# A change to a kernel

A Trainium2 kernel in raw Bass. Each change is traced through the code before it is run; then its result is given, and at the end why.

## The inputs

From the reference program:

~~~python
kernel_name = 'mk_seq_preln_d2_jaxref_r8_393f93'
~~~

The reference program's inputs, by name, type and shape:

~~~text
L0_attn_x: float32 [16, 512, 128]
L0_attn_w_dw: float32 [128, 3]
L0_attn_w_pw: float32 [128, 128]
L0_attn_w_qkv: float32 [384, 128]
L0_attn_w_o: float32 [128, 128]
L0_attn_w_gate: float32 [128, 128]
L0_attn_b_gate: float32 [128]
L0_attn_ln_g: float32 [128]
L0_attn_ln_b: float32 [128]
L0_attn_w_moe_gate: float32 [4, 128]
L0_attn_w1: float32 [4, 512, 128]
L0_attn_b1: float32 [4, 512]
L0_attn_w2: float32 [4, 128, 512]
L0_attn_b2: float32 [4, 128]
L0_ffn_gate_w: float32 [8, 128]
L0_ffn_expert_w1: float32 [8, 128, 256]
L0_ffn_expert_w2: float32 [8, 256, 128]
L0_ffn_ln_gamma: float32 [128]
L0_ffn_ln_beta: float32 [128]
L1_attn_Wq: float32 [128, 128]
L1_attn_Wk: float32 [128, 128]
L1_attn_Wv: float32 [128, 128]
L1_ffn_wr: float32 [128, 8]
L1_ffn_br: float32 [8]
L1_ffn_w1: float32 [8, 128, 512]
L1_ffn_b1: float32 [8, 512]
L1_ffn_w2: float32 [8, 512, 128]
L1_ffn_b2: float32 [8, 128]
~~~

## The kernel

This version passes the check below. Parts that the changes do not touch are left out, as marked.

~~~python
from contextlib import ExitStack
from dataclasses import dataclass
import numpy as np
import concourse.bass as bass
from concourse import mybir
F32 = mybir.dt.float32
F32R = mybir.dt.float32r
BF16 = mybir.dt.bfloat16
I32 = mybir.dt.int32
U32 = mybir.dt.uint32
ALU = mybir.AluOpType
ACT = mybir.ActivationFunctionType
AX = mybir.AxisListType
P = 128
BATCHES = 16
SEQ = 512
CT = SEQ // P
TOKENS = BATCHES * SEQ
TILES = TOKENS // P
HEADS, HD = 16, 8
MOE = 4
MOE_CHUNKS = 512 // P
EXPERTS = 8
LN_EPS = 1e-5
ROW = (132, 260)
COL_TV = 128
COL_X, COL_ID = 128, 257
SLOT = 256
REGION = TOKENS + SLOT
NSLOT = 40
DEPTH = 8
# ... lines 32 to 42 left out
WCOLS = {}
# ... lines 44 to 53 left out
NW = _columns()
CCOLS = {}
def _const_columns():
    at = 0
    for name, n in [("ident", P), ("cos", SEQ), ("sin", SEQ), ("tri", P), ("block", P),
                    ("heads", HEADS), ("before", P), ("ids", TILES), ("iota", EXPERTS),
# ... lines 60 to 62 left out
    return at
NCONST = _const_columns()
# ... lines 65 to 71 stand in the diff
    with ExitStack() as ctx:
        def sb(name, shape, dt=F32):
            return ctx.enter_context(nc.sbuf_tensor(name, shape, dt))
        X = sb("X", [P, TILES, P])
        W = sb("W", [P, NW])
        C = sb("C", [P, NCONST])
        before = sb("before", [P, P], BF16)
        ones = sb("ones", [P, P], BF16)
        minus_half = sb("minus_half", [P, CT])
        eps = sb("eps", [P, CT])
        scratch = sb("scratch", [P, 2])
# ... lines 83 to 87 left out
        PS = ctx.enter_context(nc.psum_tensor("PS", [P, 8, 512], F32))
        def w(name):
            a, b = WCOLS[name]
            return W[:, a:b]
        def c(name):
            a, b = CCOLS[name]
            return C[:, a:b]
        scattered = [[ctx.enter_context(nc.semaphore(f"scattered{layer}_{u}")) for u in range(2)] for layer in range(2)]
        stored = [[ctx.enter_context(nc.semaphore(f"stored{layer}_{u}")) for u in range(DEPTH)] for layer in range(2)]
        shared = dict(nc=nc, X=X, w=w, c=c, PS=PS, before=before, ones=ones,
                      minus_half=minus_half, eps=eps, scratch=scratch)
        slots = dict(slot_row=slot_row, slot_expert=slot_expert, where=where)
        with ExitStack() as front, ExitStack() as sems:
            H = front.enter_context(nc.sbuf_tensor("H", [P, TOKENS], F32))
# ... lines 102 to 109 stand in the diff
            routed(0, sems=sems, rows=rows_dram[0], weights=wr0, dest=mid_dram, stored=stored[0], **slots, **shared)
            softmax_attention(sems=sems, mid=mid_dram, rows=rows_dram[1], scattered=scattered[1], **slots, **shared)
            routed(1, sems=sems, rows=rows_dram[1], weights=wr1, dest=out, stored=stored[1], **slots, **shared)
def clear_semaphores(nc):
    nc.all_engine_barrier(sem_only=True)
    used = sorted(nc.released_uncleared_semaphores)
    nc.gpsimd.sem_clear(range(used[0], used[-1] + 1))
    nc.all_engine_barrier(sem_only=True)
def after_previous(eng, sem, b, per=1):
    if not (isinstance(b, int) and b == 0):
        eng.wait_ge(sem, b * per)
# ... lines 121 to 128 stand in the diff
        def sem(name):
            return sems.enter_context(nc.semaphore("a_" + name))
        st = sb("st", [P, CT, 6])
# ... lines 132 to 138 stand in the diff
        x1T = sb("x1T", [P, 2, SEQ])
        delta = sb("delta", [P, 2, SEQ])
# ... lines 141 to 145 left out
        vm = sb("vm", [P, 2, CT, 4, P])
# ... lines 147 to 152 left out
        state = sb("state", [P, CT - 1, P])
        den = sb("den", [P, 2, CT * HEADS])
# ... lines 155 to 162 stand in the diff
        scale2 = sb("scale2", [P, 2, CT])
        sb2 = sb("sb2", [P, 2, SEQ])
# ... lines 165 to 193 stand in the diff
        block = ctx.enter_context(nc.Block(no_gpsimd_drain=True))
        ident = c("ident")
        COPIES = 16 * 8
        def diagonal(t, u, tile):
            base = t[:, u, tile, 0, 0:1]
            ap = [list(base.ap[0]), [P + HD, 4], [4 * HD, 4], [1, HD]]
            return bass.AP(tensor=base.tensor, offset=base.offset, ap=ap)
# ... lines 201 to 210 stand in the diff
            steps(None, 0, 0, None, None, None)
            steps(None, 1, 1, 0, None, None)
# ... lines 213 to 216 left out
            with eng.Fori(0, (BATCHES - 6) // 2) as i:
# ... lines 218 to 220 left out
            steps(BATCHES - 2, 0, None, BATCHES - 1, BATCHES - 3, BATCHES - 4)
            steps(BATCHES - 1, 1, None, None, BATCHES - 2, BATCHES - 3)
            steps(None, 0, None, None, BATCHES - 1, BATCHES - 2)
        @block.sync
# ... lines 225 to 243 stand in the diff
                    for j in range(4):
                        for o in range(2):
                            to = 32 * j + HD // 2 * o
                            sp.dma_start(dst[to:to + HD // 2, u, :, :],
# ... lines 248 to 262 stand in the diff
            sp.wait_ge(x_in, 16 * BATCHES)
# ... lines 264 to 292 stand in the diff
                nc.gpsimd.tensor_tensor(x2c[:, :], x2c[:, :], sb2[:, 0, :], ALU.mult).then_inc(scaled, 1)
            def shift_z(b):
                pool.wait_ge(scaled, b + 1)
                nc.gpsimd.tensor_tensor(x2c[:, :], x2c[:, :], sb2[:, 1, :], ALU.add).then_inc(z_ready, 1)
            def mask_last(b, t):
                pool.wait_ge(raw_ready, 4 * b + t + 1)
# ... lines 299 to 304 stand in the diff
                    pool.wait_ge(gate_psum, c_ + 1)
                nc.gpsimd.tensor_tensor(delta[:, 1 - u, 1:], x1T[:, 1 - u, 1:], x1T[:, 1 - u, 0:SEQ - 1],
                                        ALU.subtract).then_inc(delta_ready, 1)
            def sum_rotated(f, n):
                pool.wait_ge(qk_read, 2 * f + n + 1)
                nc.gpsimd.tensor_tensor(rot[:, n, 0, :], rot[:, n, 0, :], rot[:, n, 1, :], ALU.add).then_inc(rot_summed, 1)
            def weigh_keys(f, u):
                pool.wait_ge(kp_ready, f + 1)
                after_previous(pool, den_psum, f)
# ... lines 314 to 320 stand in the diff
                    sum_rotated(f, 1)
                if b is not None:
# ... lines 323 to 338 stand in the diff
                    weigh_keys(f, u)
                if b is not None:
                    mask_last(b, 3)
            stages(pool, steps)
# ... lines 343 to 362 stand in the diff
            def values(b, u):
                pe.wait_ge(qk_read, 2 * b + 2)
                for t in range(CT):
                    mm = nc.tensor.matmul(PS[:, 0, t * P:(t + 1) * P], x1T[:, u, t * P:(t + 1) * P],
# ... lines 367 to 400 left out
            def weigh(b, u, t):
# ... lines 402 to 407 left out
                for j in range(4):
# ... lines 409 to 412 left out
                    for g in range(4):
                        mm = nc.tensor.matmul(PS[32 * g:32 * g + 32, 5, t * P:(t + 1) * P],
                                              vm[:, u, t, j, 32 * g:32 * g + 32],
# ... lines 416 to 418 left out
            def denominators(b):
                pe.wait_ge(prod_ready, b + 1)
                pe.wait_ge(state_ready, 3 * b + 1)
                for t in range(CT):
# ... lines 423 to 435 stand in the diff
                pe.wait_ge(attn_ready, b + 1)
                pe.wait_ge(th_ready, b + 1)
                nc.tensor.matmul(PS[:, 7, :], w("o"), attn[:, :], start=True, stop=True).then_inc(wo_psum, 1)
            def turn_x2(b):
                pe.wait_ge(x2_step, 2 * b + 2)
                for t in range(CT):
                    tokens = x2T[:, t * P:(t + 1) * P] if final(b) else x2T[:, :].rearrange("d (p t) -> d t p", t=CT)[:, t, :]
                    mm = nc.tensor.transpose(PS[:, 7, t * P:(t + 1) * P], tokens, ident)
                mm.then_inc(x2_psum, 1)
            def turn_z(b):
                pe.wait_ge(zn_ready, 1)
# ... lines 447 to 457 stand in the diff
                mm.then_inc(lg_psum, 1)
            def steps(b, u, n, f, c_, e_):
# ... lines 460 to 469 left out
                if b is not None:
                    update_state(b, u, 0)
# ... lines 472 to 497 stand in the diff
                    project(n, u, "k", 1)
# ... lines 499 to 520 stand in the diff
                nc.scalar.activation(x2c[:, :], x2T[:, :], ACT.Copy).then_inc(x2_copied, 1)
            def spread_scale2_out(b):
                act.wait_ge(shift2_ready, b + 1)
                after_previous(act, sb2_in, b, 16)
                act.dma_start(z_dram.rearrange("s (p t) -> p s t", p=P), scale2[:, :, :]).then_inc(scale2_out, 16)
            def spread_scale2_in(b):
                act.wait_ge(scale2_out, 16 * b + 16)
                after_previous(act, z_ready, b)
                act.dma_start(sb2[:, :, :], z_dram.unsqueeze(0).to_broadcast([P, 2, SEQ])).then_inc(sb2_in, 16)
            def normalise_last():
                act.wait_ge(shift2_ready, BATCHES)
                act.wait_ge(lg_psum, BATCHES - 1)
                for t in range(CT):
                    ins = nc.scalar.activation(z[:, t, :], PS[:, 7, t * P:(t + 1) * P], ACT.Identity,
                                               bias=scale2[:, 1, t:t + 1], scale=scale2[:, 0, t:t + 1])
                ins.then_inc(zn_ready, 1)
            def copy_v(b, u):
# ... lines 538 to 541 left out
                for t in range(CT):
                    src = PS[:, 0, t * P:(t + 1) * P].rearrange("p (g j m) -> p j g m", j=4, m=HD)
                    ins = nc.scalar.activation(diagonal(vm, u, t), src, ACT.Copy)
# ... lines 545 to 549 left out
            def raw_scores(b, t):
# ... lines 551 to 555 left out
                nc.scalar.activation(am[:, 3, :], PS[:, 4, :], ACT.Copy).then_inc(raw_ready, 1)
            def copy_k(b):
                act.wait_ge(kT_psum, b + 1)
                nc.scalar.activation(ktok[:, :, :].rearrange("p c d -> p (c d)"), PS[:, 6, P:CT * P],
                                     ACT.Copy).then_inc(ktok_ready, 1)
# ... lines 561 to 567 stand in the diff
                act.dma_start(den_dram.rearrange("h t p -> (h t) p"), denT[CT * HEADS:, :]).then_inc(den_out, 16)
            def spread_den_in(b):
                act.wait_ge(den_out, 16 * b + 16)
                after_previous(act, wo_psum, b)
                src = den_dram.rearrange("h t p -> h (t p)").unsqueeze(1).to_broadcast([HEADS, HD, SEQ])
# ... lines 573 to 578 stand in the diff
                after_previous(act, lg_psum, b)
                nc.scalar.activation(h[:, :], x2c[:, :], ACT.Identity, bias=w("ln_b"), scale=w("ln_g"))
                nc.scalar.activation(columns(H, b), x2c[:, :], ACT.Identity, bias=w("ln_b"), scale=w("ln_g")).then_inc(H_ready, 1)
            def scale_last():
                act.wait_ge(zT_psum, 1)
                nc.scalar.activation(h[:, :], PS[:, 7, :], ACT.Identity, bias=w("ln_b"), scale=w("ln_g"))
                nc.scalar.activation(columns(H, BATCHES - 1), PS[:, 7, :], ACT.Identity, bias=w("ln_b"),
                                     scale=w("ln_g")).then_inc(H_ready, 1)
# ... lines 587 to 591 left out
            def steps(b, u, n, f, c_, e_):
# ... lines 593 to 597 left out
                    exps(f, 0)
                if b is not None:
# ... lines 600 to 622 stand in the diff
                    raw_scores(b, 3)
                if e_ is not None:
                    copy_logits(e_, c_)
                if final(c_):
                    normalise_last()
                    scale_last()
                    copy_logits(c_, None)
# ... lines 630 to 654 stand in the diff
                for t in range(CT):
                    ins = nc.vector.bn_aggr(mv[:, t, :], st[:, t, :])
                ins.then_inc(ln1_stats, 1)
            def rotate(b, n):
                after_previous(dve, phi_ready, b, 2)
                dve.wait_ge(qk_psum, 2 * b + n + 1)
                nc.vector.tensor_tensor(rot[:, n, 0, :], PS[:, 1 - n, :], c("cos"), ALU.mult)
                for o in range(2):
                    at, to = slice(64 * o, 64 * o + 64), slice(64 - 64 * o, 128 - 64 * o)
                    ins = nc.vector.tensor_tensor(rot[to, n, 1, :], PS[at, 1 - n, :], c("sin")[at], ALU.mult)
# ... lines 665 to 677 left out
                nc.vector.tensor_tensor(state[:, t, :], PS[:, 6, 0:P], c("block"), ALU.mult).then_inc(state_ready, 1)
# ... lines 679 to 684 left out
            def mask_scores(b, t):
                for j in range(3):
# ... lines 687 to 691 left out
                    nc.vector.tensor_tensor(am[:, j, :].rearrange("p (g q) -> p g q", g=4),
                                            PS[:, 1 + j, :].rearrange("p (g q) -> p g q", g=4),
                                            c("tri").unsqueeze(1).to_broadcast([P, 4, P]), ALU.mult).then_inc(am_ready, 1)
            def divide(b):
                dve.wait_ge(am_used, 16 * b + 16)
                dve.wait_ge(rdT_in, 16 * b + 16)
                nc.vector.tensor_tensor(attn[:, :], PS[:, 5, :], rdT[:, :], ALU.mult).then_inc(attn_ready, 1)
            def close(b):
# ... lines 700 to 706 stand in the diff
                nc.vector.tensor_tensor(x2T[:, :], x2T[:, :], x1c[:, :], ALU.add).then_inc(x2_step, 1)
            def stats2(b):
                dve.wait_ge(x2_psum, b + 1)
                after_previous(dve, shift2_ready, b)
                for t in range(CT):
                    nc.vector.bn_stats(st2[:, t, :], PS[:, 7, t * P:(t + 1) * P]).then_inc(ln2, 1)
                wait_apart(dve, nc, ln2, CT * b + CT, scratch)
                for t in range(CT):
                    ins = nc.vector.bn_aggr(mv2[:, t, :], st2[:, t, :])
                ins.then_inc(ln2_stats, 1)
            def residual2(b):
# ... lines 718 to 728 stand in the diff
                    divide(c_)
# ... lines 730 to 750 left out
                if f is not None:
# ... lines 752 to 757 stand in the diff
        def sb(name, shape, dt=F32):
            return ctx.enter_context(nc.sbuf_tensor("m_" + name, shape, dt))
        def sem(name):
            return sems.enter_context(nc.semaphore("m_" + name))
# ... lines 762 to 767 left out
        carrier = sb("carrier", [P, CT])
# ... lines 769 to 786 left out
        block = ctx.enter_context(nc.Block(no_gpsimd_drain=True))
        ident = c("ident")
# ... lines 789 to 831 left out
        def _(sp):
            for q in range(MOE):
                sp.dma_start(raw2[:, q * SEQ:(q + 1) * SEQ], w2t[:, q * SEQ:(q + 1) * SEQ]).then_inc(w2_in[q], 16)
            sp.wait_ge(gT_ready, 1)
            sp.dma_start(gates_dram.rearrange("(h e) t p -> (e t) h p", h=2), gT[:, :, :]).then_inc(gates_out, 16)
            sp.wait_ge(gates_out, 16)
            def one(b, v, p, r, tp, tr):
                if b is not None:
                    if isinstance(b, int) and b == 1:
                        sp.wait_ge(w_split, 2 * MOE)
                    if not isinstance(b, int) or b >= 2:
                        sp.wait_ge(oe_ready, MOE * (b + (-1)))
                    src = gates_dram[:, bass.ds(b * CT, CT), :].rearrange("e t p -> e (t p)").unsqueeze(0)
                    sp.dma_start(gb[v][:, :, :], src.to_broadcast([P, MOE, SEQ])).then_inc(gb_in[v], 16)
            over_batches(sp, one)
            routing.sp_padding(sp)
        @block.gpsimd
        def _(pool):
            routing.pool_begin(pool)
            def sums(b, e, v):
                acc = oe[:, total_of(v), :]
                if e == 1:
                    pool.wait_ge(oe_ready, MOE * b + 1)
                    nc.gpsimd.tensor_tensor(carrier[:, :], minus_half[:, :], minus_half[:, :], ALU.mult).then_inc(carried, 1)
                    nc.gpsimd.tensor_tensor(acc, acc, XT[:, bass.ds(b * SEQ, SEQ)], ALU.add).then_inc(with_x, 1)
                    pool.wait_ge(with_x, b + 1)
                pool.wait_ge(oe_ready, MOE * b + e + 1)
                if e > 1:
                    pool.wait_ge(summed, 3 * b + e - 1)
                nc.gpsimd.tensor_tensor(acc, acc, oe[:, e, :], ALU.add).then_inc(summed, 1)
            def one(b, v, p, r, tp, tr):
                if p is not None:
                    sums(p, 2, 1 - v)
                    sums(p, 3, 1 - v)
                route(routing.pool_inverse_deviation, pool, p, 1 - v, tp)
                if b is not None:
                    sums(b, 1, v)
                route(routing.pool_scatter, pool, r, v, tr)
            over_batches(pool, one)
            routing.pool_end(pool)
# ... lines 872 to 1062 left out
        self.layer, self.nc, self.X, self.c, self.before, self.ones = layer, nc, X, c, before, ones
        self.minus_half, self.eps, self.scratch, self.rows = minus_half, eps, scratch, rows
# ... lines 1065 to 1068 left out
        self.bias = w("br1")
        self.bank = PS[:, bank, :]
        def sb(name, shape, dt=F32):
            return ctx.enter_context(nc.sbuf_tensor(f"r{layer}_" + name, shape, dt))
        def sem(name):
            return sems.enter_context(nc.semaphore(f"r{layer}_" + name))
        self.st = sb("st", [P, CT, 6])
        self.mv = sb("mv", [P, CT, 2])
        self.ve = sb("ve", [P, CT])
        self.rstd = sb("rstd", [P, CT])
# ... lines 1079 to 1088 left out
        self.shift = sb("shift", [P, CT])
# ... lines 1090 to 1110 left out
        self.xn_ready = sem("xn_ready")
# ... lines 1112 to 1313 left out
            mm = nc.tensor.transpose(self.bank[:, t * P:(t + 1) * P], self.row[:, u, t, 0:P], self.c("ident"))
# ... lines 1315 to 1372 left out
        def sb(name, shape, dt=F32):
            return ctx.enter_context(nc.sbuf_tensor(f"f{layer}_" + name, shape, dt))
        def sem(name):
            return sems.enter_context(nc.semaphore(f"f{layer}_" + name))
# ... lines 1377 to 1383 left out
        mv = sb("mv", [P, 2, 2, 2])
        ve = sb("ve", [P, 2, 2])
        rstd = sb("rstd", [P, 2, 2])
# ... lines 1387 to 1391 left out
        weights_in = [sem(f"weights_in{u}") for u in range(DEPTH)]
# ... lines 1393 to 1397 left out
        block = ctx.enter_context(nc.Block(no_gpsimd_drain=True))
        ident = c("ident")
# ... lines 1400 to 1408 left out
        def since(s, n):
            return not isinstance(s, int) or s >= n
# ... lines 1411 to 1413 left out
        def _(sp):
            def load(s, u):
                r = sp.value_load(slot_row[0:1, bass.ds(s, 1)], min_val=0, max_val=ROWS - SLOT)
                e = sp.value_load(slot_expert[0:1, bass.ds(s, 1)], min_val=0, max_val=EXPERTS - 1)
                if since(s, DEPTH):
                    sp.wait_ge(res_ready, s - (DEPTH - 1))
                sp.dma_start(row[:, u, :, :], rows[bass.ds(r, SLOT), :].rearrange("(p a) r -> p a r", a=2)).then_inc(rows_in[u], 16)
                sp.dma_start(wt[:, u, :], weights[bass.ds(e, 1), :, :].rearrange("o p n -> (o p) n")).then_inc(weights_in[u], 16)
            def store_pair(s, u):
                sp.wait_ge(res_ready, s + 2)
                sp.dma_start(dest[s * SLOT:(s + 2) * SLOT, :].rearrange("(n p a) d -> p n a d", n=2, a=2),
                             res[:, u:u + 2, :, :]).then_inc(stored[u + 1], 16)
            if layer:
                over_slots(sp, lambda s, u, turn: load(s, u))
            else:
                for s in range(NSLOT):
                    load(s, s % DEPTH)
                    if s >= DEPTH and s % 2:
                        store_pair(s - DEPTH - 1, (s - 1) % DEPTH)
                for u in range(0, DEPTH, 2):
                    store_pair(NSLOT - DEPTH + u, u)
                for u in range(1, DEPTH, 2):
                    sp.wait_ge(stored[u], 16 * NSLOT // DEPTH)
        @block.gpsimd
        def _(pool):
            def inverse_deviation(s, v):
                pool.wait_ge(mv_ready, s + 1)
                nc.gpsimd.tensor_tensor(ve[:, v, :], mv[:, v, :, 1], eps[:, 0:2], ALU.add).then_inc(ve_done, 1)
                pool.wait_ge(ve_done, s + 1)
                nc.gpsimd.tensor_tensor(rstd[:, v, :], ve[:, v, :], minus_half[:, 0:2], ALU.pow).then_inc(rstd_ready, 1)
# ... lines 1444 to 1603 left out
def softmax_attention(nc, sems, X, w, c, PS, before, ones, minus_half, eps, scratch, mid, rows, slot_row, slot_expert, where, scattered):
    with ExitStack() as ctx:
        def sb(name, shape, dt=F32):
            return ctx.enter_context(nc.sbuf_tensor("s_" + name, shape, dt))
        def sem(name):
            return sems.enter_context(nc.semaphore("s_" + name))
        qk = sb("qk", [P, P])
        st = sb("st", [P, CT, 6])
        mv = sb("mv", [P, CT, 2])
        ve = sb("ve", [P, CT])
        rstd = sb("rstd", [P, CT])
        xn = sb("xn", [P, CT, P])
# ... lines 1616 to 1630 left out
        xn_ready = sem("xn_ready"); xT_psum = sem("xT_psum"); xT_ready = sem("xT_ready")
# ... lines 1632 to 1635 left out
        block = ctx.enter_context(nc.Block(no_gpsimd_drain=True))
        ident = c("ident")
        routing = Routing(1, ctx, nc, sems, X, w, c, PS, before, ones, minus_half, eps, scratch, rows, slot_row, slot_expert, where,
                          bank=7, scattered=scattered, x_ready=x_ready)
        OUT = (6, 1)
# ... lines 1641 to 1658 left out
        def _(sp):
            routing.sp_padding(sp)
        @block.gpsimd
        def _(pool):
            def inverse_deviation(b):
                pool.wait_ge(ln_stats, b + 1)
                nc.gpsimd.tensor_tensor(ve[:, :], mv[:, :, 1], eps[:, 0:CT], ALU.add).then_inc(ve_done, 1)
                pool.wait_ge(ve_done, b + 1)
                nc.gpsimd.tensor_tensor(rstd[:, :], ve[:, :], minus_half[:, :], ALU.pow).then_inc(rstd_ready, 1)
# ... lines 1668 to 1695 left out
            def turn_xn(b):
                pe.wait_ge(xn_ready, b + 1)
                after_previous(pe, v_ready, b)
                for t in range(CT):
                    mm = nc.tensor.transpose(PS[:, 0, t * P:(t + 1) * P], xn[:, t, :], ident)
                mm.then_inc(xT_psum, 1)
# ... lines 1702 to 1708 left out
                    mm = nc.tensor.matmul(PS[:, 0, t * P:(t + 1) * P], xT[:, u, t * P:(t + 1) * P], w("v1"),
                                          start=True, stop=True)
# ... lines 1711 to 1819 left out
            def normalise(b):
                dve.wait_ge(rstd_ready, b + 1)
                after_previous(dve, xT_psum, b)
                for t in range(CT):
                    xt = X[:, bass.ds(b * CT + t, 1), :].rearrange("p o d -> p (o d)")
                    ins = nc.vector.tensor_scalar(xn[:, t, :], xt, mv[:, t, 0:1], rstd[:, t:t + 1],
                                                  ALU.subtract, ALU.mult)
                ins.then_inc(xn_ready, 1)
# ... lines 1828 to 1898 left out
    wsmall = np.concatenate([t[n] for n in WCOLS], axis=1)
    w1t = i["L0_attn_w1"].transpose(2, 0, 1).reshape(P, MOE * 512)
# ... lines 1901 to 1921 left out
~~~

## The check

Each version is built for the chip and then run in the instruction-level simulator with its race detector on. The run must end, and the outputs must be finite and agree with the reference within bounds. A version can fail by a data race, a semaphore race, a deadlock, NaN or inf, wrong values, a read of memory that it has not written, or a refusal by the build. The simulator fills memory that was never written with NaN and refuses most reads of bytes that still belong to an earlier tile.

## Change 1, to the kernel above

~~~diff
--- before.py
+++ after.py
@@ -65,7 +65,6 @@
 def program(nc, x, xt, wsmall, consts, w1t, w2t, wr0, wr1, out):
     rows_dram = [nc.dram_tensor(f"rows{i}", (ROWS, ROW[i]), F32, kind="Internal").ap() for i in range(2)]
     gates_dram = nc.dram_tensor("gates", (MOE, TILES, P), F32, kind="Internal").ap()
-    rstd_dram = nc.dram_tensor("rstd_rows", (SEQ,), F32, kind="Internal").ap()
     z_dram = nc.dram_tensor("z_rows", (2, SEQ), F32, kind="Internal").ap()
     den_dram = nc.dram_tensor("den_rows", (HEADS, CT, P), F32, kind="Internal").ap()
     mid_dram = nc.dram_tensor("mid", (NSLOT * SLOT, P), F32, kind="Internal").ap()
@@ -102,8 +101,8 @@
             LG = front.enter_context(nc.sbuf_tensor("LG", [P, TILES * MOE], F32))
             raw1 = front.enter_context(nc.sbuf_tensor("raw1", [P, MOE * 512], F32))
             w1_in = [sems.enter_context(nc.semaphore(f"w1_in{q}")) for q in range(MOE)]
-            attention_front(sems=sems, x=x, xt=xt, wsmall=wsmall, consts=consts, W=W, C=C, rstd_dram=rstd_dram, z_dram=z_dram,
-                            den_dram=den_dram, H=H, LG=LG, raw1=raw1, w1_in=w1_in, w1t=w1t, **shared)
+            setup(sems=sems, wsmall=wsmall, consts=consts, W=W, C=C, **shared)
+            attention_front(sems=sems, x=x, xt=xt, z_dram=z_dram, den_dram=den_dram, H=H, LG=LG, raw1=raw1, w1_in=w1_in, w1t=w1t, **shared)
             mixture(sems=sems, H=H, LG=LG, raw1=raw1, w1_in=w1_in, gates_dram=gates_dram, w2t=w2t, rows=rows_dram[0], scattered=scattered[0], **slots, **shared)
         clear_semaphores(nc)
         with ExitStack() as sems:
@@ -121,8 +120,30 @@
 def wait_apart(dve, nc, sem, value, scratch):
     dve.wait_ge(sem, value)
     nc.vector.memset(scratch[:, 0:1], 0.0)
-def attention_front(nc, sems, X, w, c, PS, before, ones, minus_half, eps, scratch, H, LG, raw1, w1_in, w1t, x, xt, wsmall, consts, W, C,
-                    rstd_dram, z_dram, den_dram):
+def setup(nc, sems, wsmall, consts, W, C, X, w, c, PS, before, ones, minus_half, eps, scratch):
+    with ExitStack() as ctx:
+        sem = lambda n: sems.enter_context(nc.semaphore(n))
+        weights_in, consts_in, made = sem("weights_in"), sem("consts_in"), sem("made")
+        block = ctx.enter_context(nc.Block(no_gpsimd_drain=True))
+        @block.sync
+        def _(sp):
+            sp.dma_start(W[:, :], wsmall).then_inc(weights_in, 16)
+            sp.dma_start(C[:, :], consts).then_inc(consts_in, 16)
+            sp.wait_ge(weights_in, 16)
+            sp.wait_ge(consts_in, 16)
+        @block.vector
+        def _(dve):
+            nc.vector.memset(ones[:, :], 1.0)
+            nc.vector.memset(minus_half[:, :], -0.5)
+            nc.vector.memset(eps[:, :], LN_EPS)
+            nc.vector.memset(scratch[:, 1:2], 0.0)
+            dve.wait_ge(consts_in, 16)
+            nc.vector.tensor_copy(before[:, :], c("before"))
+            dve.wait_ge(weights_in, 16)
+            nc.vector.tensor_scalar(w("b_gate"), w("b_gate"), 0.5, None, ALU.mult)
+            nc.vector.tensor_scalar(w("o"), w("o"), 0.5, None, ALU.mult)
+            nc.vector.tensor_scalar(w("v1"), w("v1"), float(P) ** -0.5, None, ALU.mult).then_inc(made, 1)
+def attention_front(nc, sems, X, w, c, PS, before, ones, minus_half, eps, scratch, H, LG, raw1, w1_in, w1t, x, xt, z_dram, den_dram):
     with ExitStack() as ctx:
         def sb(name, shape, dt=F32):
             return ctx.enter_context(nc.sbuf_tensor(name, shape, dt))
@@ -132,7 +153,9 @@
         mv = sb("mv", [P, CT, 2])
         ve = sb("ve", [P, CT])
         rstd = sb("rstd", [P, CT])
-        rb = sb("rb", [P, SEQ])
+        shift = sb("shift", [P, CT])
+        xn = sb("xn", [P, CT, P])
+        carrier = sb("carrier", [P, CT])
         x1c = sb("x1c", [P, SEQ])
         xnT = sb("xnT", [P, SEQ + 2])
         taps = sb("taps", [P, 3, P])
@@ -155,8 +178,9 @@
         denT = sb("denT", [P, P])
         rdT = sb("rdT", [P, SEQ])
         attn = rdT
-        th = sb("th", [P, SEQ])
+        centre = state[:, 0, :]
         x2T = sb("x2T", [P, SEQ])
+        th = x2T
         st2 = sb("st2", [P, CT, 6])
         mv2 = sb("mv2", [P, CT, 2])
         ve2 = sb("ve2", [P, CT])
@@ -165,29 +189,27 @@
         x2c = sb("x2c", [P, SEQ])
         h = sb("h", [P, SEQ])
         z = h[:, :].rearrange("p (c d) -> p c d", c=CT)
-        minus_one = sb("minus_one", [P, CT]); negated2 = sb("negated2", [P, CT])
-        centre = state[:, 0, :]
-        weights_in = sem("weights_in"); consts_in = sem("consts_in"); made = sem("made")
-        x_in = sem("x_in"); xt_in = sem("xt_in"); xnT_in = sem("xnT_in"); zeroed = sem("zeroed"); act_const = sem("act_const")
+        minus_one = sb("minus_one", [P, CT]); negated = sb("negated", [P, CT]); negated2 = sb("negated2", [P, CT])
+        x_in = sem("x_in"); xt_in = sem("xt_in"); zeroed = sem("zeroed"); act_const = sem("act_const")
         ln1 = sem("ln1"); ln1_stats = sem("ln1_stats"); ve1_done = sem("ve1_done"); rstd1_ready = sem("rstd1_ready")
-        rstd_out = sem("rstd_out"); rb_in = sem("rb_in"); xn_ready = sem("xn_ready")
-        centre_ready = sem("centre_ready"); centred_psum = sem("centred_psum")
+        xn_ready = sem("xn_ready"); xnT_psum = sem("xnT_psum"); xnT_ready = sem("xnT_ready")
+        centre_ready = sem("centre_ready"); centred_psum = sem("centred_psum"); router_ready = sem("router_ready")
         taps_made = sem("taps_made"); pw_psum = sem("pw_psum"); x1_ready = sem("x1_ready")
         delta_ready = sem("delta_ready")
         qk_psum = sem("qk_psum"); qk_read = sem("qk_read"); rot_summed = sem("rot_summed"); exp_ready = sem("exp_ready")
         phi_ready = sem("phi_ready"); v_psum = sem("v_psum"); v_ready = sem("v_ready")
         kT_psum = sem("kT_psum"); ktok_ready = sem("ktok_ready")
         q_stacked = sem("q_stacked"); k_stacked = sem("k_stacked")
-        x1_copied = sem("x1_copied"); x2_copied = sem("x2_copied")
+        x1_copied = sem("x1_copied"); carried = sem("carried")
         kp_ready = sem("kp_ready"); prod_ready = sem("prod_ready")
         scores_psum = sem("scores_psum"); am_ready = sem("am_ready"); raw_ready = sem("raw_ready"); last_ready = sem("last_ready"); am_used = sem("am_used")
         state_psum = sem("state_psum"); state_ready = sem("state_ready")
         den_psum = sem("den_psum"); den_step = sem("den_step"); denT_psum = sem("denT_psum"); denT_ready = sem("denT_ready")
         den_out = sem("den_out"); rdT_in = sem("rdT_in")
-        attn_ready = sem("attn_ready"); gate_psum = sem("gate_psum")
+        num_psum = sem("num_psum"); attn_ready = sem("attn_ready"); gate_psum = sem("gate_psum")
         wo_psum = sem("wo_psum"); th_ready = sem("th_ready"); x2_step = sem("x2_step")
         x2_psum = sem("x2_psum"); ln2 = sem("ln2"); ln2_stats = sem("ln2_stats"); ve2_done = sem("ve2_done")
-        rstd2_ready = sem("rstd2_ready"); shift2_ready = sem("shift2_ready"); x_added = sem("x_added")
+        rstd2_ready = sem("rstd2_ready"); shift1_ready = sem("shift1_ready"); shift2_ready = sem("shift2_ready"); x_added = sem("x_added"); x2_copied = sem("x2_copied")
         scale2_out = sem("scale2_out"); sb2_in = sem("sb2_in"); scaled = sem("scaled"); z_ready = sem("z_ready")
         zn_ready = sem("zn_ready"); zT_psum = sem("zT_psum"); H_ready = sem("H_ready")
         lg_psum = sem("lg_psum"); lg_ready = sem("lg_ready")
@@ -201,10 +223,10 @@
         XT = X[:, :, :].rearrange("p t d -> p (t d)")
         def columns(t, b):
             return t[:, bass.ds(b * SEQ, SEQ)]
+        def final(c_):
+            return isinstance(c_, int) and c_ == BATCHES - 1
         def tokens(b, t):
             return H[:, bass.ds(b * SEQ + t * P, P)]
-        def final(c_):
-            return isinstance(c_, int) and c_ == BATCHES - 1
         def since(b, n):
             return not isinstance(b, int) or b >= n
         def stages(eng, steps):
@@ -225,19 +247,9 @@
         def _(sp):
             def load(b):
                 after_previous(sp, x_in, b, 16)
-                src = x[bass.ds(b, 1), :, :].rearrange("o (p c) d -> p (o c) d", p=P)
+                src = x[bass.ds(b, 1), :, :].rearrange("o (c p) d -> p (o c) d", p=P)
                 sp.dma_start(columns(H, b).rearrange("p (c d) -> p c d", c=CT), src).then_inc(x_in, 16)
                 sp.dma_start(columns(XT, b), xt[:, bass.ds(b * SEQ, SEQ)]).then_inc(xt_in, 16)
-            def load_rows(b):
-                after_previous(sp, pw_psum, b)
-                sp.dma_start(xnT[:, 2:], xt[:, bass.ds(b * SEQ, SEQ)]).then_inc(xnT_in, 16)
-            def spread_rstd(b):
-                sp.wait_ge(rstd1_ready, b + 1)
-                after_previous(sp, rb_in, b, 16)
-                sp.dma_start(rstd_dram.rearrange("(p t) -> p t", p=P), rstd[:, :]).then_inc(rstd_out, 16)
-                sp.wait_ge(rstd_out, 16 * b + 16)
-                after_previous(sp, xn_ready, b)
-                sp.dma_start(rb[:, :], rstd_dram.unsqueeze(0).to_broadcast([P, SEQ])).then_inc(rb_in, 16)
             def stack(b, u):
                 for which, (src, dst, signal) in enumerate([(qphi, qr, q_stacked), (kphi, kr, k_stacked)]):
                     sp.wait_ge(phi_ready, 2 * b + which + 1)
@@ -248,15 +260,9 @@
                                          src[64 * o + 16 * j:64 * o + 16 * j + 16, u, :]).then_inc(signal, 16)
             def steps(b, u, n, f, c_, e_):
                 if n is not None:
-                    if not isinstance(n, int) or n > 1:
-                        load(n)
-                    load_rows(n)
-                    spread_rstd(n)
+                    load(n)
                 if f is not None:
                     stack(f, 1 - u)
-            load(0)
-            sp.dma_start(C[:, :], consts).then_inc(consts_in, 16)
-            load(1)
             stages(sp, steps)
             for q in range(MOE):
                 sp.dma_start(raw1[:, q * SEQ:(q + 1) * SEQ], w1t[:, q * SEQ:(q + 1) * SEQ]).then_inc(w1_in[q], 16)
@@ -264,29 +270,20 @@
         @block.gpsimd
         def _(pool):
             nc.gpsimd.memset(minus_one[:, :], -1.0).then_inc(act_const, 1)
+            nc.gpsimd.memset(carrier[:, :], 0.0)
             nc.gpsimd.memset(xnT[:, 0:2], 0.0)
-            nc.gpsimd.memset(delta[:, :, 0:1], 0.0).then_inc(act_const, 1)
-            pool.wait_ge(act_const, 2)
-            pool.wait_ge(made, 1)
-            def inverse_deviation(b):
-                pool.wait_ge(ln1_stats, b + 1)
-                nc.gpsimd.tensor_tensor(ve[:, :], mv[:, :, 1], eps[:, 0:CT], ALU.add).then_inc(ve1_done, 1)
-                pool.wait_ge(ve1_done, b + 1)
-                after_previous(pool, rstd_out, b, 16)
-                nc.gpsimd.tensor_tensor(rstd[:, :], ve[:, :], minus_half[:, :], ALU.pow).then_inc(rstd1_ready, 1)
-            def inverse_deviation2(b):
-                pool.wait_ge(ln2_stats, b + 1)
-                nc.gpsimd.tensor_tensor(negated2[:, :], mv2[:, :, 0], minus_one[:, :], ALU.mult)
-                nc.gpsimd.tensor_tensor(ve2[:, :], mv2[:, :, 1], eps[:, 0:CT], ALU.add).then_inc(ve2_done, 1)
-                pool.wait_ge(ve2_done, b + 1)
-                after_previous(pool, scale2_out, b, 16)
-                nc.gpsimd.tensor_tensor(scale2[:, 0, :], ve2[:, :], minus_half[:, :], ALU.pow).then_inc(rstd2_ready, 1)
-                pool.wait_ge(rstd2_ready, b + 1)
-                nc.gpsimd.tensor_tensor(scale2[:, 1, :], negated2[:, :], scale2[:, 0, :], ALU.mult).then_inc(shift2_ready, 1)
-            def scale_x(b):
-                pool.wait_ge(rb_in, 16 * b + 16)
-                pool.wait_ge(xnT_in, 16 * b + 16)
-                nc.gpsimd.tensor_tensor(xnT[:, 2:], xnT[:, 2:], rb[:, :], ALU.mult).then_inc(xn_ready, 1)
+            nc.gpsimd.memset(delta[:, :, 0:1], 0.0)
+            nc.gpsimd.memset(vm[:, :, :, :, :], 0.0).then_inc(zeroed, 1)
+            pool.wait_ge(act_const, 1)
+            def inverse_deviation(b, stats_ready, mean_var, sums, done, result, ready, offset, offset_ready, used, below, per=1):
+                pool.wait_ge(stats_ready, b + 1)
+                after_previous(pool, used, b, per)
+                nc.gpsimd.tensor_tensor(below[:, :], mean_var[:, :, 0], minus_one[:, :], ALU.mult)
+                nc.gpsimd.tensor_tensor(sums[:, :], mean_var[:, :, 1], eps[:, 0:CT], ALU.add).then_inc(done, 1)
+                pool.wait_ge(done, b + 1)
+                nc.gpsimd.tensor_tensor(result, sums[:, :], minus_half[:, :], ALU.pow).then_inc(ready, 1)
+                pool.wait_ge(ready, b + 1)
+                nc.gpsimd.tensor_tensor(offset, below[:, :], result, ALU.mult).then_inc(offset_ready, 1)
             def scale_z(b):
                 pool.wait_ge(x2_copied, b + 1)
                 pool.wait_ge(sb2_in, 16 * b + 16)
@@ -299,6 +296,11 @@
                 last = am[:, 3, :].rearrange("p (g q) -> p g q", g=4)
                 nc.gpsimd.tensor_tensor(last, last, c("tri").unsqueeze(1).to_broadcast([P, 4, P]),
                                         ALU.mult).then_inc(last_ready, 1)
+            def keep_x1(b, u):
+                after_previous(pool, x2_step, b, 2)
+                after_previous(pool, carried, b)
+                nc.gpsimd.tensor_tensor(carrier[:, :], minus_half[:, :], minus_half[:, :], ALU.mult).then_inc(carried, 1)
+                nc.gpsimd.tensor_copy(x1c[:, :], x1T[:, u, :]).then_inc(x1_copied, 1)
             def differences(f, u, c_):
                 pool.wait_ge(x1_ready, f + 1)
                 if c_ is not None:
@@ -314,7 +316,7 @@
                 nc.gpsimd.tensor_tensor(prod[:, :], qphi[:, 1 - u, :], kp[:, :], ALU.mult).then_inc(prod_ready, 1)
             def steps(b, u, n, f, c_, e_):
                 if n is not None:
-                    inverse_deviation(n)
+                    inverse_deviation(n, ln1_stats, mv, ve, ve1_done, rstd[:, :], rstd1_ready, shift[:, :], shift1_ready, xn_ready, negated)
                 if f is not None:
                     sum_rotated(f, 0)
                     differences(f, u, c_)
@@ -323,16 +325,13 @@
                     mask_last(b, 0)
                 if e_ is not None:
                     scale_z(e_)
-                if n is not None:
-                    scale_x(n)
-                if b is None and n is not None and n == 0:
-                    nc.gpsimd.memset(vm[:, :, :, :, :], 0.0).then_inc(zeroed, 1)
-                if b is not None:
+                if b is not None:
+                    keep_x1(b, u)
                     mask_last(b, 1)
                 if e_ is not None:
                     shift_z(e_)
                 if c_ is not None:
-                    inverse_deviation2(c_)
+                    inverse_deviation(c_, ln2_stats, mv2, ve2, ve2_done, scale2[:, 0, :], rstd2_ready, scale2[:, 1, :], shift2_ready, scale2_out, negated2, 16)
                 if b is not None:
                     mask_last(b, 2)
                 if f is not None:
@@ -343,20 +342,24 @@
         @block.tensor
         def _(pe):
             pe.wait_ge(centre_ready, 1)
-            nc.tensor.matmul(PS[:, 1, 0:3 * P], centre, taps[:, :, :].rearrange("p k d -> p (k d)"), start=True, stop=True)
-            nc.tensor.matmul(PS[:, 2, 0:EXPERTS], centre, w("router0"), start=True, stop=True).then_inc(centred_psum, 1)
+            nc.tensor.matmul(PS[:, 1, 0:EXPERTS], centre, w("router0"), start=True, stop=True).then_inc(centred_psum, 1)
             pe.wait_ge(taps_made, 1)
-            def pointwise(b):
+            def turn_xn(b):
                 pe.wait_ge(xn_ready, b + 1)
                 after_previous(pe, v_ready, b)
-                if since(b, 2):
-                    pe.wait_ge(denT_ready, b + (-1))
+                for t in range(CT):
+                    mm = nc.tensor.transpose(PS[:, 0, t * P:(t + 1) * P], xn[:, t, :], ident)
+                mm.then_inc(xnT_psum, 1)
+            def pointwise(b):
+                pe.wait_ge(xnT_ready, b + 1)
                 for k in range(3):
                     mm = nc.tensor.matmul(PS[:, 0, :], taps[:, k, :], xnT[:, k:k + SEQ], start=(k == 0), stop=(k == 2))
                 mm.then_inc(pw_psum, 1)
             def project(b, u, name, n):
                 pe.wait_ge(x1_ready, b + 1)
                 after_previous(pe, qk_read, b, 2)
+                if isinstance(b, int) and b == 0 and n == 0:
+                    pe.wait_ge(router_ready, 1)
                 if n == 0 and since(b, 2):
                     pe.wait_ge(am_ready, 12 * (b + (-1)) - 2)
                 nc.tensor.matmul(PS[:, 1 - n, :], w(name), x1T[:, u, :], start=True, stop=True).then_inc(qk_psum, 1)
@@ -423,13 +426,15 @@
                     mm = nc.tensor.matmul(PS[:, 6, P + t * HEADS:P + (t + 1) * HEADS], prod[:, t * P:(t + 1) * P],
                                           c("heads"), start=False, stop=True, skip_group_check=True)
                 mm.then_inc(den_psum, 1)
-            def turn_den(b):
+            def turn_den(b, c_):
                 pe.wait_ge(den_step, 2 * b + 2)
-                pe.wait_ge(v_ready, BATCHES if isinstance(b, int) and b >= BATCHES - 2 else b + 2)
-                nc.tensor.transpose(PS[:, 0, 0:P], den[:, :, :].rearrange("p a n -> p (a n)"), ident).then_inc(denT_psum, 1)
+                if c_ is not None:
+                    pe.wait_ge(ln2, CT * c_ + CT)
+                nc.tensor.transpose(PS[:, 7, 0:P], den[:, :, :].rearrange("p a n -> p (a n)"), ident).then_inc(denT_psum, 1)
             def gate(b, u):
                 if since(b, 2):
                     pe.wait_ge(lg_ready, b + (-1))
+                pe.wait_ge(denT_ready, b + 1)
                 pe.wait_ge(delta_ready, b + 1)
                 nc.tensor.matmul(PS[:, 7, :], w("gate"), delta[:, u, :], start=True, stop=True).then_inc(gate_psum, 1)
             def project_out(b):
@@ -447,11 +452,13 @@
                 for t in range(CT):
                     mm = nc.tensor.transpose(PS[:, 7, t * P:(t + 1) * P], z[:, t, :], ident)
                 mm.then_inc(zT_psum, 1)
-            def logits(b, c_):
+            def logits(b, c_, d):
                 pe.wait_ge(H_ready, b + 1)
                 bank = 0 if final(c_) and not final(b) else 7
                 if c_ is not None:
                     pe.wait_ge(ln2, CT * c_ + CT)
+                if d is not None:
+                    pe.wait_ge(denT_ready, d + 1)
                 for t in range(CT):
                     mm = nc.tensor.matmul(PS[:, bank, t * MOE:(t + 1) * MOE], h[:, t * P:(t + 1) * P], w("moe_gate"),
                                           start=True, stop=True)
@@ -472,26 +479,29 @@
                     weigh(b, u, 0)
                     scores(b, u, 1, f)
                     denominators(b)
+                if n is not None:
+                    turn_xn(n)
                 if c_ is not None:
                     turn_x2(c_)
                 if b is not None:
                     update_state(b, u, 1)
-                    turn_den(b)
                     weigh(b, u, 1)
                     scores(b, u, 2, f)
+                if b is not None:
+                    turn_den(b, c_)
                 if n is not None:
                     pointwise(n)
                 if b is not None:
                     update_state(b, u, 2)
                     weigh(b, u, 2)
                     scores(b, u, 3, f)
+                if e_ is not None:
+                    logits(e_, c_, b)
                 if n is not None:
                     project(n, u, "q", 0)
-                if e_ is not None:
-                    logits(e_, c_)
                 if final(c_):
                     turn_z(c_)
-                    logits(c_, None)
+                    logits(c_, None, None)
                 if b is not None:
                     weigh(b, u, 3)
                 if n is not None:
@@ -499,22 +509,27 @@
             stages(pe, steps)
         @block.scalar
         def _(act):
-            act.dma_start(W[:, :], wsmall).then_inc(weights_in, 16)
             nc.scalar.preload_act_table(ACT.Exp)
-            act.wait_ge(act_const, 2)
+            act.wait_ge(act_const, 1)
+            act.wait_ge(zeroed, 1)
             act.wait_ge(centred_psum, 1)
-            nc.scalar.activation(taps[:, :, :].rearrange("p k d -> p (k d)"), PS[:, 1, 0:3 * P], ACT.Copy)
-            nc.scalar.activation(w("router0"), PS[:, 2, 0:EXPERTS], ACT.Copy).then_inc(taps_made, 1)
-            act.wait_ge(zeroed, 1)
+            nc.scalar.activation(w("router0"), PS[:, 1, 0:EXPERTS], ACT.Copy).then_inc(router_ready, 1)
+            def copy_xnT(b):
+                act.wait_ge(xnT_psum, b + 1)
+                after_previous(act, pw_psum, b)
+                nc.scalar.activation(xnT[:, 2:], PS[:, 0, :], ACT.Copy).then_inc(xnT_ready, 1)
+            def normalise(b):
+                act.wait_ge(shift1_ready, b + 1)
+                after_previous(act, xnT_psum, b)
+                for t in range(CT):
+                    ins = nc.scalar.activation(xn[:, t, :], tokens(b, t), ACT.Identity, bias=shift[:, t:t + 1], scale=rstd[:, t:t + 1])
+                ins.then_inc(xn_ready, 1)
             def copy_x1(b, u):
                 act.wait_ge(pw_psum, b + 1)
                 if since(b, 2):
+                    act.wait_ge(x1_copied, b + (-1))
                     act.wait_ge(delta_ready, b + (-1))
                 nc.scalar.activation(x1T[:, u, :], PS[:, 0, :], ACT.Copy).then_inc(x1_ready, 1)
-            def keep_x1(b, u):
-                after_previous(act, x2_step, b, 2)
-                act.wait_ge(x1_ready, b + 1)
-                nc.scalar.activation(x1c[:, :], x1T[:, u, :], ACT.Copy).then_inc(x1_copied, 1)
             def keep_x2(b):
                 act.wait_ge(x2_step, 2 * b + 2)
                 after_previous(act, H_ready, b)
@@ -561,7 +576,7 @@
             def copy_den(b):
                 act.wait_ge(denT_psum, b + 1)
                 after_previous(act, den_out, b, 16)
-                nc.scalar.activation(denT[:, :], PS[:, 0, 0:P], ACT.Copy).then_inc(denT_ready, 1)
+                nc.scalar.activation(denT[:, :], PS[:, 7, 0:P], ACT.Copy).then_inc(denT_ready, 1)
             def spread_den_out(b):
                 act.wait_ge(denT_ready, b + 1)
                 after_previous(act, rdT_in, b, 16)
@@ -573,6 +588,8 @@
                 act.dma_start(rdT[:, :], src).then_inc(rdT_in, 16)
             def gate_tanh(b):
                 act.wait_ge(gate_psum, b + 1)
+                after_previous(act, x2_psum, b)
+                after_previous(act, x_added, b)
                 nc.scalar.activation(th[:, :], PS[:, 7, :], ACT.Tanh, bias=w("b_gate"), scale=0.5).then_inc(th_ready, 1)
             def scale_h(b):
                 act.wait_ge(z_ready, b + 1)
@@ -600,23 +617,28 @@
                     raw_scores(b, 0)
                 if f is not None:
                     exps(f, 1)
+                if n is not None:
+                    normalise(n)
+                if f is not None:
                     copy_v(f, 1 - u)
                 if b is not None:
                     raw_scores(b, 1)
-                    keep_x1(b, u)
-                    copy_den(b)
-                    spread_den_out(b)
+                if n is not None:
+                    copy_xnT(n)
                 if e_ is not None:
                     scale_h(e_)
                 if c_ is not None and not final(c_):
                     keep_x2(c_)
                 if b is not None:
                     raw_scores(b, 2)
-                    spread_den_in(b)
+                    copy_den(b)
+                    spread_den_out(b)
                 if c_ is not None and not final(c_):
                     spread_scale2_out(c_)
                 if n is not None:
                     copy_x1(n, u)
+                if b is not None:
+                    spread_den_in(b)
                 if c_ is not None and not final(c_):
                     spread_scale2_in(c_)
                 if b is not None:
@@ -630,25 +652,9 @@
             stages(act, steps)
         @block.vector
         def _(dve):
-            nc.vector.memset(ones[:, :], 1.0)
-            nc.vector.memset(minus_half[:, :], -0.5)
-            nc.vector.memset(scratch[:, 1:2], 0.0)
-            nc.vector.memset(eps[:, :], LN_EPS).then_inc(made, 1)
-            def prepare():
-                dve.wait_ge(consts_in, 16)
-                nc.vector.tensor_copy(before[:, :], c("before"))
-                nc.vector.tensor_scalar(centre, ident, 1.0 / P, None, ALU.subtract)
-                dve.wait_ge(weights_in, 16)
-                nc.vector.tensor_scalar(w("b_gate"), w("b_gate"), 0.5, None, ALU.mult)
-                nc.vector.tensor_scalar(w("o"), w("o"), 0.5, None, ALU.mult)
-                nc.vector.tensor_scalar(w("v1"), w("v1"), float(P) ** -0.5, None, ALU.mult)
-                for k in range(2):
-                    nc.vector.tensor_scalar(taps[:, k, :], w("pw"), w("dw")[:, k:k + 1], None, ALU.mult)
-                nc.vector.scalar_tensor_tensor(taps[:, 2, :], w("pw"), w("dw")[:, 2:3], ident, ALU.mult,
-                                               ALU.add).then_inc(centre_ready, 1)
             def stats(b):
                 dve.wait_ge(x_in, 16 * b + 16)
-                after_previous(dve, rstd1_ready, b)
+                after_previous(dve, shift1_ready, b)
                 for t in range(CT):
                     nc.vector.bn_stats(st[:, t, :], tokens(b, t)).then_inc(ln1, 1)
                 wait_apart(dve, nc, ln1, CT * b + CT, scratch)
@@ -700,7 +706,6 @@
                 dve.wait_ge(wo_psum, b + 1)
                 dve.wait_ge(th_ready, b + 1)
                 after_previous(dve, x2_copied, b)
-                after_previous(dve, x_added, b)
                 nc.vector.scalar_tensor_tensor(x2T[:, :], th[:, :], 1.0, PS[:, 7, :], ALU.add, ALU.mult).then_inc(x2_step, 1)
                 dve.wait_ge(x2_step, 2 * b + 1)
                 dve.wait_ge(x1_copied, b + 1)
@@ -718,11 +723,15 @@
                 dve.wait_ge(x2_step, 2 * b + 2)
                 dve.wait_ge(xt_in, 16 * b + 16)
                 nc.vector.tensor_tensor(columns(XT, b), columns(XT, b), x2T[:, :], ALU.add).then_inc(x_added, 1)
+            def make_taps():
+                nc.vector.tensor_scalar(centre, ident, 1.0 / P, None, ALU.subtract).then_inc(centre_ready, 1)
+                for k in range(2):
+                    nc.vector.tensor_scalar(taps[:, k, :], w("pw"), w("dw")[:, k:k + 1], None, ALU.mult)
+                nc.vector.scalar_tensor_tensor(taps[:, 2, :], w("pw"), w("dw")[:, 2:3], ident, ALU.mult,
+                                               ALU.add).then_inc(taps_made, 1)
             def steps(b, u, n, f, c_, e_):
                 if n is not None:
                     stats(n)
-                    if isinstance(n, int) and n == 0:
-                        prepare()
                 if f is not None:
                     rotate(f, 0)
                 if c_ is not None:
@@ -752,6 +761,7 @@
                     prefix(f, 1 - u)
                 if b is not None:
                     mask_scores(b, 3)
+            make_taps()
             stages(dve, steps)
 def mixture(nc, sems, X, w, c, PS, before, ones, minus_half, eps, scratch, H, LG, raw1, w1_in, gates_dram, w2t, rows, slot_row, slot_expert, where, scattered):
     with ExitStack() as ctx:
~~~

### Trace

1. Hunks in diff order.
- `program` drops `rstd_dram` and calls a new `setup` before `attention_front`.
- `setup` is a Block of its own: SP loads W and C; DVE makes constants.
- Allocations: `rb` and the separate `th` go; `shift`, `xn`, `carrier` and `negated` come; `th = x2T`.
- Semaphores: `xnT_in`, `rstd_out`, `rb_in` go; `xnT_psum`, `xnT_ready`, `router_ready`, `carried`, `num_psum`, `shift1_ready` come.
- SP: x is loaded as `(c p)`; `load_rows` and `spread_rstd` go.
- Pool: memsets, a shared `inverse_deviation`, and `keep_x1` (moved from ACT).
- PE: `turn_xn`, `pointwise`, `turn_den` now in bank 7, new waits in `gate` and `logits`.
- ACT: `normalise`, `copy_xnT`, `copy_den` from bank 7, new waits in `gate_tanh`.
- DVE: `make_taps`; `close` loses its `x_added` wait.

2. Does `setup` supply every byte before its first read? SP waits for `weights_in` and `consts_in` inside the Block. DVE waits for each before reading `c("before")` and `w("b_gate")`. The three scaled weights are separate columns. `made` has no waiter. Later readers sit in the next Block, and `mixture` relies on the same boundary for DVE results of `attention_front`. `no_gpsimd_drain` excludes only Pool, which has no work in `setup`. The keyword arguments match both signatures. Closed.

3. Space: 1024 fp32 columns leave (`rb`, `th`). 512 arrive with `xn`, plus three small `[P, CT]` tensors. SBUF use falls. Semaphores grow by three in total; the full count cannot be formed from the printed lines.

4. Start-up. DVE `make_taps` writes `centre` and increments `centre_ready`. PE multiplies by `router0` into bank 1. ACT waits `centred_psum`, writes `router0`, increments `router_ready`. Is bank 1 overwritten too soon? `project(0, 0, "q", 0)` waits `router_ready` 1. `taps` are written by DVE, and PE waits `taps_made`. The zero columns `xnT[:, 0:2]` come from a Pool memset without an increment. The later `vm` memset increments `zeroed`, and each Q7 core takes its instructions in order on its own partitions, so completion of `vm` covers it. ACT waits `zeroed` before `xnT_ready`. Closed.

5. Arithmetic of the first norm. Old: the taps were centred and rows scaled by rstd. New: `bias=shift`, `scale=rstd`, with shift = -mean * rstd, and uncentred taps. These agree. Layout: `(c p)` puts token 128c+p at partition p of block c. The transpose of block t lands in columns t*128 on, natural order, as `xt` has. The residual uses X from `xt`, untouched. `z_dram` still uses `(p t)` with the matching `(p t)` view in `turn_x2`. The values agree.

6. First-norm chain, n=0, 1, 9, 15. DVE `stats(n)` waits `shift1_ready` n, so `mv` is free. Pool waits `ln1_stats` n+1 and `xn_ready` n, so `rstd`, `shift` are free. ACT waits `shift1_ready` n+1 and `xnT_psum` n. H bytes from the DMA are covered through `x_in`, stats and `shift1_ready`. PE waits `xn_ready` n+1 and `v_ready` n. ACT `copy_xnT` waits `xnT_psum` n+1 and `pw_psum` n. `pointwise` waits `xnT_ready` n+1, which also covers the ACT read of bank 0. No gap appears.

7. Bank 0, step b=7 (f=8, n=9). `turn_xn(9)` waits `v_ready` 9, which is `copy_v(8)`. On ACT `normalise(9)` stands before `copy_v(8)`, and `normalise` needs only Pool's first work of the step and `xnT_psum` 9. The wait can be met as long as `values(8)` is issued before `turn_xn(9)`; that line is left out, but old `pointwise` had the same `v_ready` wait slightly later. `update_state` and `weigh` do not require it. In the last step `logits(14, 15, None)` uses bank 0 behind `H_ready` 15, which ACT gives after `copy_v(15)`.

8. Bank 7 with `turn_den`, step b=7 (c_=6, e_=5). `gate(6)` waits `lg_ready` 5 and `denT_ready` 7: both come from step 6 (`logits(4)` gives 5). The tanh read is closed by `th_ready` before `project_out(6)`. `turn_x2(6)` waits `x2_step` 14. `turn_den(7, 6)` waits `ln2` 28, the end of stats on those transposes. `logits(5, 6, 7)` waits `denT_ready` 8. At b=0, c_ is None and bank 7 is fresh. At c_=15, `gate(15)` waits `denT_ready` 16 and `lg_ready` 14, both reached. The bank is never shared by two engines. Collisions are closed by these waits.

9. Could the new `ln2` wait before `scores(b, u, 3, f)` lock DVE? `stats2` needs `turn_x2`, issued earlier on PE. On DVE only `mask_scores(b, 3)` depends on scores 3, and that is the last DVE item printed. The exact place of `stats2` is left out; Pool's `inverse_deviation(c_)` before `mask_last(b, 2)` fits an early one. ACT reaches `copy_den(b)` after `raw_scores(b, 2)`, and PE issues scores 2 before `turn_den`. No cycle is seen.

10. `th` aliased to `x2T`. `gate_tanh(b)` overwrites the previous x2. Its readers: PE `turn_x2(b-1)`, closed by `x2_psum` b; DVE `residual2(b-1)`, closed by `x_added` b; ACT `keep_x2(b-1)`, which stands on ACT before `copy_den(b)`, whose `denT_ready` b+1 `gate(b)` waits for before it gives `gate_psum` b+1, and `close` also waits `x2_copied`. `close` then computes in place, element by element. The dropped `x_added` wait is implied by `th_ready`. Old `close(b)` already needed `x_added` b, so `residual2(b-1)` precedes it on DVE, and the new wait is not circular.

11. `keep_x1(b)` on Pool. x1T for b was awaited by Pool in `differences(b)` one step earlier (`x1_ready` b+1). `x1c` is free after `x2_step` 2b. `copy_x1(n)` waits `x1_copied` n-1 = b+1, so slot u is safe. Deadlock? Pool waits there for `close(b-1)` in step b. `mask_last(b, 0)` is already issued, so weigh 0 and mask 1 proceed; `close` must precede scores 2 because `turn_x2` does. `close(b-1)` itself needs `x1_copied` b, from the previous step. The wait is met. `carrier` writes are separated by `carried`, and the memset lies behind Pool's own `ve1_done` wait.

12. `inverse_deviation` for the second norm: `below` has no increment, but the later sum increments `done`, and each core owns its partitions. `scale2` is protected by `scale2_out` 16c. `shift2_ready` still gates `stats2`. Sound.

13. SP: `load(n)` keeps the `x_in` chain. The `xt_in` increments share one counter with the same pacing by `stack`, waiting on `phi_ready`; the removed rstd waits concerned other semaphores. Residual risk is small.

14. Weighing: no printed line leads to a fault. The riskiest new access is the denominator transpose in bank 7, closed by `ln2` before it and `denT_ready` in `logits` and `gate` after it; the aliased `th` comes next, closed by `x2_psum` and `x_added`. Unseen step order leaves some deadlock risk. The forecast is a pass.

Verdict before the run: it passes the check (chance of passing: 80 in 100).

### Result

The version passed the check. It also gave the right result on a Trainium2 chip.

## Why change 1 passed

A near version deadlocked:

~~~text
DeadlockException: Deadlock detected!
simulate(): machine quiescent with 11 timeline(s) still parked — deadlock:
  Core 0: PE waits for ACT, ACT waits for PE.
  The program has branches, so an instruction said to be still to come may never run.
  Core 0: PE is stuck at I-967 (EventSemaphore, just before kernel.py:439): a_denT_ready (Sem170) is 1 and must be >= 2. ACT I-2768 (Activation, kernel.py:579) would add 1, but comes 26 instructions after I-2732, where ACT is stuck; 6 more instructions would add to it.
[cut]
~~~

From that version to this one:

~~~diff
--- before.py
+++ after.py
@@ -435,5 +435,5 @@
                 if since(b, 2):
                     pe.wait_ge(lg_ready, b + (-1))
-                pe.wait_ge(denT_ready, BATCHES if final(b) else b + 2)
+                pe.wait_ge(denT_ready, b + 1)
                 pe.wait_ge(delta_ready, b + 1)
                 nc.tensor.matmul(PS[:, 7, :], w("gate"), delta[:, u, :], start=True, stop=True).then_inc(gate_psum, 1)
~~~

The tightest place is bank 7. `turn_den` now writes the denominator transpose to `PS[:, 7, 0:P]`, and `gate` overwrites that bank in the next step. `pe.wait_ge(denT_ready, b + 1)` makes `gate(b)` wait until ACT's `copy_den(b)` has read it. That copy belongs to the step before, so the wait can be met.

Ahead of `gate(0)` and `gate(1)`, `logits` makes no such wait. From step b=2 on, `logits(e_, c_, b)` also waits `denT_ready` d+1. Before that, `e_` is None.

The near version waited `b + 2`. Its message has `a_denT_ready` at 1 and needing 2, which is `gate(0)` in step b=1. The increment to 2 is `copy_den(1)`, which needs `turn_den(1)`. PE issues that after `turn_x2(0)`, and `turn_x2(0)` needs `close(0)`, hence `gate(0)`. PE would thus wait for its own later work, through ACT. The call of `gate` is left out, but this chain puts it before `turn_den`. ACT is parked 26 instructions before that copy; which wait holds it is not shown.

The deciding rule comes from the code: an in-order queue must not wait for a count that its own later instruction enables. Dropping the wait altogether is not run. By the PSUM page, a TensorE write against a ScalarE read of one bank and quadrant would collide if no other wait kept them apart in time.

The trace in hindsight. The forecast was right. Step 8 decided it: `gate(6)` waits `lg_ready` 5 and `denT_ready` 7, both from step 6, and `logits(5, 6, 7)` waits 8. These recount correctly, as do `ln2` 28 and `gate(15)` with 16 and 14. Steps 7, 8 and 9 rested on left-out lines, namely the places of `values`, `gate` and `stats2`. Step 13's "Residual risk is small" was a judgement on the shared `xt_in` counter. The pass settles the deadlock doubts of steps 7, 9 and 11 for this program, and the checker's view of step 13. The correct chip result shows no fault there either, without proving every timing.

To carry over. When a result moves to a shared PSUM bank, check that the next writer waits for the reader of the previous use, and that the count awaited comes from work already issued on its own queue. Test the first steps, where an optional stage such as `logits` is absent and cannot supply the order.
